# A change to a kernel

A Trainium2 kernel in raw Bass. Each change is traced through the code before it is run; then its result is given, and at the end why.

## The inputs

From the reference program:

~~~python
kernel_name = 'mk_conv_attn_hybrid_d2_conv_nchw128_r2_78ef41'
_drawn_inputs = setup_inputs
def setup_inputs(seed: int=0):
    np.random.seed(seed)
    _w = jnp.asarray
    def _rec_inputs():
        import jax
        import jax.numpy as jnp
        _gk = jax.random.key(seed)
        x = -0.0005207 + 1.001 * jax.random.normal(jax.random.fold_in(_gk, 1), (4, 64, 32, 32), jnp.float32)
        return x
    x = _rec_inputs()
    def _L0_conv_setup():
        import jax, jax.numpy as jnp
        import numpy as np
        B, C, H, W = (4, 64, 32, 32)
        MEDIA_C = 32
        key = jax.random.key(seed)
        ks = jax.random.split(key, 5)
        return {'x': jax.random.normal(ks[0], (B, C, H, W), dtype=jnp.float32), 'wq': jax.random.normal(ks[1], (MEDIA_C, C), dtype=jnp.float32) * (1.0 / np.sqrt(C)), 'wk': jax.random.normal(ks[2], (MEDIA_C, C), dtype=jnp.float32) * (1.0 / np.sqrt(C)), 'wv': jax.random.normal(ks[3], (MEDIA_C, C), dtype=jnp.float32) * (1.0 / np.sqrt(C)), 'wo': jax.random.normal(ks[4], (C, MEDIA_C), dtype=jnp.float32) * (1.0 / np.sqrt(MEDIA_C))}
    _L0_conv_all = _L0_conv_setup()
    _L0_conv_in = {k: v for k, v in _L0_conv_all.items() if k in ('wq', 'wk', 'wv', 'wo')}
    del _L0_conv_all
    def _L1_attn_setup():
        import jax, jax.numpy as jnp
        import numpy as np
        key = jax.random.key(seed)
        inputs = jax.random.normal(key, (4, 2048, 64), dtype=jnp.float32)
        return {'inputs': inputs}
    _L1_attn_all = _L1_attn_setup()
    _L1_attn_in = {k: v for k, v in _L1_attn_all.items() if k in ()}
    del _L1_attn_all
    def _L1_ffn_setup():
        import jax, jax.numpy as jnp
        import numpy as np
        B, N, D, C, E, K = (8, 4096, 64, 64, 8, 2)
        key = jax.random.key(seed)
        k0, k1, k2 = jax.random.split(key, 3)
        x = jax.random.normal(k0, (B, N, D), dtype=jnp.float32)
        router_w = jax.random.normal(k1, (D, E), dtype=jnp.float32) * 0.05
        router_b = jnp.zeros((E,), dtype=jnp.float32)
        expert_w = jax.random.normal(k2, (E, D, C), dtype=jnp.float32) * (1.0 / np.sqrt(D))
        expert_b = jnp.zeros((E, C), dtype=jnp.float32)
        return {'x': x, 'router_w': router_w, 'router_b': router_b, 'expert_w': expert_w, 'expert_b': expert_b}
    _L1_ffn_all = _L1_ffn_setup()
    _L1_ffn_in = {k: v for k, v in _L1_ffn_all.items() if k in ('router_w', 'router_b', 'expert_w', 'expert_b')}
    del _L1_ffn_all
    return {'x': x, 'L0_conv_wq': _L0_conv_in['wq'], 'L0_conv_wk': _L0_conv_in['wk'], 'L0_conv_wv': _L0_conv_in['wv'], 'L0_conv_wo': _L0_conv_in['wo'], 'L1_ffn_router_w': _L1_ffn_in['router_w'], 'L1_ffn_router_b': _L1_ffn_in['router_b'], 'L1_ffn_expert_w': _L1_ffn_in['expert_w'], 'L1_ffn_expert_b': _L1_ffn_in['expert_b']}
def setup_inputs(seed=0):
    import zlib
    import numpy as np
    out = dict(_drawn_inputs(seed))
    spreads = {'L1_ffn_router_b': (0.0, 0.1), 'L1_ffn_expert_b': (0.0, 0.274)}
    factors = {}
    for name, (base, spread) in spreads.items():
        noise = np.random.default_rng([zlib.crc32(name.encode()), seed]).standard_normal(out[name].shape)
        drawn = base * np.exp(spread * noise) if base else spread * noise
        out[name] = jnp.asarray(drawn.astype(out[name].dtype))
    for name, factor in factors.items():
        out[name] = (out[name] * factor).astype(out[name].dtype)
    return out
~~~

## The kernel

This version passes the check below. Parts that the changes do not touch are left out, as marked.

~~~python
from contextlib import ExitStack
import concourse.bass as bass
from concourse import mybir
ALU = mybir.AluOpType
ACT = mybir.ActivationFunctionType
AX = mybir.AxisListType
F32 = mybir.dt.float32
F32R = mybir.dt.float32r
F16 = mybir.dt.float16
P = 128
B, C, N, M, E = 4, 64, 1024, 32, 8
CHUNK = 512
T = N // P
EPS = 1e-5
ONE = M
ROW = 3 * M
ROOT_C = float(C) ** 0.5
SHIFT = float(C) / 2
RING = 3
DEEP = 4
def per_tile(name, b):
    return [(f"{name}{t}", b) for t in range(T)]
HEAD = [("w3", 0), ("q", 0), ("k", 0), ("vx", 0)] + per_tile("mx", 0) + [("q", 1), ("k", 1), ("vx", 1), ("mr", 0)]
FIRST = [("st0", 0), ("st1", 0), ("mx0", 1), ("st2", 0), ("mx1", 1), ("st3", 0), ("mx2", 1), ("mx3", 1), ("st4", 0),
         ("mx4", 1), ("st5", 0), ("mx5", 1), ("st6", 0), ("mx6", 1), ("st7", 0), ("mx7", 1), ("mr", 1), ("po", 0)]
SECOND = [("st0", 1), ("st1", 1), ("st2", 1), ("q", 2), ("st3", 1), ("k", 2), ("st4", 1), ("vx", 2), ("st5", 1),
          ("uT", 0), ("mx0", 2), ("st6", 1), ("mx1", 2), ("st7", 1), ("mx2", 2)]
THIRD = [("s0", 0), ("mx3", 2), ("s1", 0), ("po", 1), ("mx4", 2), ("s2", 0), ("q", 3), ("s3", 0), ("mx5", 2),
         ("k", 3), ("s4", 0), ("mx6", 2), ("s5", 0), ("uT", 1), ("mx7", 2), ("s6", 0), ("vx", 3), ("s7", 0),
         ("mr", 2), ("mx0", 3), ("mx1", 3)]
FOURTH = [("st0", 2), ("st1", 2), ("mx2", 3), ("st2", 2), ("st3", 2), ("mx3", 3), ("st4", 2), ("st5", 2), ("wT", 0),
          ("st6", 2), ("st7", 2), ("rt", 0), ("mx4", 3)]
FIFTH = [("s0", 1), ("s1", 1), ("mx5", 3), ("po", 2), ("s2", 1), ("s3", 1), ("mx6", 3), ("s4", 1), ("e0", 0),
         ("s5", 1), ("uT", 2), ("mx7", 3), ("e1", 0), ("s6", 1), ("e2", 0), ("s7", 1), ("mr", 3), ("e3", 0)]
SIXTH = [("st0", 3), ("st1", 3), ("st2", 3), ("st3", 3), ("yT", 0), ("st4", 3), ("st5", 3), ("wT", 1), ("st6", 3),
         ("st7", 3), ("rt", 1)]
SEVENTH = [("s0", 2), ("s1", 2), ("po", 3), ("s2", 2), ("s3", 2), ("e0", 1), ("s4", 2), ("e1", 1), ("s5", 2),
           ("uT", 3), ("e2", 1), ("s6", 2), ("e3", 1), ("s7", 2)]
EIGHTH = [("s0", 3), ("s1", 3), ("s2", 3), ("s3", 3), ("yT", 1), ("s4", 3), ("s5", 3), ("wT", 2), ("s6", 3),
          ("rt", 2), ("s7", 3), ("e0", 2)]
TAIL = [("e1", 2), ("e2", 2), ("wT", 3), ("e3", 2), ("rt", 3), ("e0", 3), ("e1", 3), ("e2", 3), ("e3", 3)]
ORDER = HEAD + FIRST + SECOND + THIRD + FOURTH + FIFTH + SIXTH + SEVENTH + EIGHTH + TAIL
PLACE = {use: (n % RING, n) for n, use in enumerate(ORDER)}
def chunk(h):
    return slice(h * CHUNK, (h + 1) * CHUNK)
def col(tile):
    return (tile % 2) * CHUNK + (tile // 2) * P
def build(nc, x, wq, wk, wv, wo, rw, rb, ew, eb, out):
    ctx = ExitStack()
    with ctx:
        def sb(name, shape, dt=F32):
            return ctx.enter_context(nc.sbuf_tensor(name, shape, dt))
        def sem(name):
            return ctx.enter_context(nc.semaphore(name))
        def two(name, shape, dt=F32):
            return [sb(f"{name}_{n}", shape, dt) for n in range(2)]
# ... lines 57 to 62 left out
        ramp = sb("ramp", [P, T, E])
        w3 = sb("w3", [ROW, 2, C])
        wo4 = sb("wo4", [C, 4, M])
        w1 = sb("w1", [P, 2, 3, M], F32R)
        w2 = sb("w2", [P, 2, 3, M], F32R)
        vx1 = sb("vx1", [P, M + C], F32R)
# ... lines 69 to 78 left out
        tile_mask = sb("tile_mask", [T * E, T])
        xin = sb("xin", [P, B, N])
        xst = two("xst", [P, N], F32R)
        qst = two("qst", [P, N], F32R)
# ... lines 83 to 120 left out
        pick2 = sb("pick2", [P, T, E])
        gm = sb("gm", [P, 7, T])
        gate_t = sb("gate_t", [T * E, P])
        prod = sb("prod", [P, T // 2, E, 2, C])
        half = sb("half", [P, E // 2, 2, C])
        quart = sb("quart", [P, E // 4, 2, C])
        ysum = sb("ysum", [P, T, C])
        ybias = sb("ybias", [P, T, C])
        yres = sb("yres", [P, T, C])
        y = sb("y", [P, T, C])
        ring = ctx.enter_context(nc.psum_tensor("ring", [P, RING, 2, CHUNK], F32))
        acc1 = ctx.enter_context(nc.psum_tensor("acc1", [P, CHUNK], F32))
        acc2 = ctx.enter_context(nc.psum_tensor("acc2", [P, CHUNK], F32))
        sum2 = [acc2, acc2, acc2, acc1]
        gates_at = [acc1, acc1, acc2, acc2]
        s_fill = sem("ring_filled")
        s_const = sem("const_ready")
        s_filler = sem("filler_ready")
        s_pool = sem("pool_step")
        s_shift = sem("shift_ready")
        s_w3 = sem("w3_loaded")
        s_wol = sem("wo_loaded")
        s_ew = sem("experts_loaded")
        s_x = [sem(f"x_loaded{b}") for b in range(B)]
        s_wr1 = sem("weights_rounded")
        s_wts = sem("weights_split")
        s_woT = sem("wo_turned")
        s_wblk = sem("wo_blk_ready")
        s_er = sem("experts_rounded")
        s_es = sem("experts_split")
        s_xr = sem("x_rounded")
        s_xs = sem("x_split")
        s_qr = sem("q_rounded")
        s_kr = sem("k_rounded")
        s_qk0 = sem("chunk_projected")
        s_qs = sem("q_split")
        s_ks = sem("k_split")
        s_vx = sem("v_and_x_ready")
        s_mx = sem("rowmax_ready")
        s_nm = sem("negmax_split")
        s_mrow = sem("maxrow_ready")
        s_p1 = sem("probs1_ready")
        s_av1 = sem("agg_summed")
        s_agg = sem("agg_ready")
        s_po = sem("projection_read")
        s_t1 = sem("tok1_step")
        s_tk1 = sem("tok1_ready")
# ... lines 168 to 209 left out
        def release(name, b):
            table = {"w3": (s_wts, 3), "q": (s_qs, b + 2), "k": (s_ks, b + 2), "vx": (s_vx, 2 * b + 2),
                     "mr": (s_mrow, 2 * b + 2), "po": (s_po, b + 1), "uT": (s_z, 2 * b + 2),
                     "wT": (s_ws, b + 1), "rt": (s_lg, b + 1), "yT": (s_ob, b + 1)}
            if name in table:
                return table[name]
            family, at = {"mx": s_mx, "st": s_p1, "s": s_p2, "e": s_prod}[name[:-1]], int(name[-1])
            return family, (T // 2 if name[0] == "e" else T) * b + at + 1
        def filled(engine, name, b):
            buf, n = PLACE[(name, b)]
            engine.wait_ge(s_fill, n + 1)
            return ring[:, buf]
        def flat(buf):
            return buf.rearrange("p a n -> p (a n)")
        class Steps:
            def __init__(self, engine, s, per_image, b):
                self.engine, self.s, self.per, self.base, self.n = engine, s, per_image, b * per_image, 0
            def then(self, instruction):
                self.n += 1
                instruction.then_inc(self.s, 1)
                self.engine.wait_ge(self.s, self.base + self.n)
            def end(self):
                assert self.n == self.per, (self.n, self.per)
        block = ctx.enter_context(nc.Block())
        @block.sync
        def _(sp):
            def load_x(b):
                for h in range(2):
                    sp.dma_start(xin[h * C:(h + 1) * C, b, :], x[b].rearrange("c h w -> c (h w)")).then_inc(s_x[b], 16)
            load_x(0)
            for n, w in enumerate((wq, wk, wv)):
                sp.dma_start(w3[n * M:(n + 1) * M, :, :], w.unsqueeze(1).to_broadcast([M, 2, C])).then_inc(s_w3, 16)
            sp.wait_ge(s_const, 1)
            for h in range(2):
                sp.dma_start(wo4[:, 2 * h, :], wo).then_inc(s_wol, 16)
            load_x(1)
            for h in range(2):
                sp.dma_start(e_in[h * C:(h + 1) * C, :, :], ew.rearrange("e d c -> d e c")).then_inc(s_ew, 16)
                sp.dma_start(r_in[h * C:(h + 1) * C, :], rw).then_inc(s_ew, 16)
            sp.dma_start(rb_all[:, :], rb.rearrange("(a e) -> a e", a=1).to_broadcast([P, E])).then_inc(s_ew, 16)
            for t in range(T):
                sp.dma_start(eb_in[t * E:(t + 1) * E, :], eb).then_inc(s_ew, 16)
            for b in range(2, B):
                load_x(b)
            flat_out = out.rearrange("b c h w -> (b c) (h w)")
            for b in range(B - 1):
                sp.wait_ge(s_ob, b + 1)
                for h in range(2):
                    sp.dma_start(flat_out[b * C:(b + 1) * C, chunk(h)], ob[b % 2][h * C:(h + 1) * C, :]).then_inc(s_out[b % 2], 16)
            b = B - 1
            for half_sum in range(2):
                sp.wait_ge(s_ob, B + half_sum)
                lo, hi = half_sum * CHUNK // 2, (half_sum + 1) * CHUNK // 2
                for h in range(2):
                    sp.dma_start(flat_out[b * C:(b + 1) * C, h * CHUNK + lo:h * CHUNK + hi],
                                 ob[b % 2][h * C:(h + 1) * C, lo:hi]).then_inc(s_out[b % 2], 16)
            sp.wait_ge(s_out[0], 2 * 32)
            sp.wait_ge(s_out[1], 3 * 32)
        @block.gpsimd
        def _(pool):
# ... lines 270 to 297 left out
            def rstd(b, s_ve, s_rs, sm):
                pool.wait_ge(s_ve, b + 1)
                pool.tensor_tensor(sm[:, 3, :], sm[:, 2, :], minus_half[:, :], ALU.pow).then_inc(s_rs, 1)
                pool.wait_ge(s_rs, b + 1)
            def split_x(b):
                pool.wait_ge(s_xr, b + 2)
                first = xst[b % 2][C:P, :]
                pool.tensor_tensor(first, xin[C:P, b, :], first.bitcast(F32), ALU.subtract).then_inc(s_xs, 1)
                pool.wait_ge(s_xs, b + 2)
            def sum_pair(b, g):
                pool.wait_ge(s_prod, (T // 2) * b + g + 1)
                p = prod[:, g]
                pool.tensor_tensor(half[:, :, :, :], p[:, 0:E // 2], p[:, E // 2:E], ALU.add).then_inc(s_half, 1)
                pool.wait_ge(s_half, (T // 2) * b + g + 1)
                pool.tensor_tensor(quart[:, :, :, :], half[:, 0:E // 4], half[:, E // 4:E // 2], ALU.add).then_inc(s_tree, 1)
                pool.wait_ge(s_tree, ((T // 2) * b + g) * 2 + 1)
                pool.tensor_tensor(ysum[:, 2 * g:2 * g + 2, :], quart[:, 0], quart[:, 1], ALU.add).then_inc(s_tree, 1)
                pool.wait_ge(s_tree, ((T // 2) * b + g) * 2 + 2)
            def residual(b):
                pool.tensor_tensor(yres[:, :, :], ysum[:, :, :], tok2[b % 2][:, :, :], ALU.add).then_inc(s_pool, 1)
                pool.wait_ge(s_pool, 7 + b)
                pool.wait_ge(s_gbs, b + 1)
                if b:
                    pool.wait_ge(s_ob, b)
                pool.tensor_tensor(y[:, :, :], yres[:, :, :], ybias[:, :, :], ALU.add).then_inc(s_y, 1)
            def experts(b):
                for g in range(T // 2):
                    sum_pair(b, g)
                residual(b)
# ... lines 327 to 341 left out
            for b, pairs in ((2, (1, 2, 3)), (3, (0, 1, 2))):
                for n, g in enumerate(pairs):
                    pool.wait_ge(s_prod, (T // 2) * b + g + 1)
                    pool.tensor_tensor(prod[:, g, 0:E // 2], prod[:, g, 0:E // 2], prod[:, g, E // 2:E],
                                       ALU.add).then_inc(s_half, 1)
        @block.tensor
        def _(pe):
            taken = iter(range(len(ORDER)))
            def take(name, b):
                buf, n = PLACE[(name, b)]
                assert n == next(taken), (name, b)
                if n >= RING:
                    pe.wait_ge(*release(*ORDER[n - RING]))
                return ring[:, buf]
            def project_qk(name, b):
                which = "qk".index(name)
                buf = take(name, b)
                if b:
                    pe.wait_ge(s_xs, b + 2)
                for h in range(2):
                    if b == 0 and which == 0:
                        pe.wait_ge(s_xs, h + 1)
                    rows = xst[b % 2][:, h * CHUNK:(h + 1) * CHUNK]
                    pe.matmul(buf[0:ROW, h, :], w1[:, which].rearrange("p r m -> p (r m)"), rows, start=True, stop=False)
                    mm = pe.matmul(buf[0:ROW, h, :], w2[:, which].rearrange("p r m -> p (r m)"), rows, start=False, stop=True)
                    if b == 0 and h == 0:
                        mm.then_inc(s_qk0, 1)
                mm.then_inc(s_fill, 1)
            def project_v(b):
                buf = take("vx", b)
                for tile in range(T):
                    toks = xst[b % 2][:, col(tile):col(tile) + P]
                    o = (tile % 4) * (M + C)
                    pe.matmul(buf[:, tile // 4, o:o + M + C], toks, vx1[:, :], start=True, stop=False)
                    mm = pe.matmul(buf[:, tile // 4, o:o + M + C], toks, vx2[:, :], start=False, stop=True)
                mm.then_inc(s_fill, 1)
            def max_scores(b, tile):
                buf = take(f"mx{tile}", b)
                if tile == 0:
                    pe.wait_ge(s_qs, b + 2)
                    pe.wait_ge(s_ks, b + 2)
                home = b % 2
                for h in range(2):
                    mm = pe.matmul(buf[:, h, :], kst[home][0:ROW, col(tile):col(tile) + P],
                                   qst[home][0:ROW, h * CHUNK:(h + 1) * CHUNK], start=True, stop=True)
                mm.then_inc(s_fill, 1)
            def max_row(b):
                buf = take("mr", b)
                pe.wait_ge(s_nm, 2 * (b + 1))
                for tile in range(T):
                    c = col(tile)
                    mm = pe.matmul(flat(buf)[0:ROW + 2, c:c + P], nmax[:, tile, :], ident_r[:, :], start=True, stop=True)
                mm.then_inc(s_fill, 1)
            def scores1(b, j):
                buf = take(f"st{j}", b)
                if j == 0:
                    pe.wait_ge(s_mrow, 2 * (b + 1))
                home = b % 2
                for h in range(2):
                    mm = pe.matmul(buf[:, h, :], qst[home][0:ROW + 2, col(j):col(j) + P],
                                   kst[home][0:ROW + 2, h * CHUNK:(h + 1) * CHUNK], start=True, stop=True)
                mm.then_inc(s_fill, 1)
            def weigh(acc, stationary, prob, j, s_p, s_sum, b):
                pe.wait_ge(s_p, T * b + j + 1)
                for h in range(2):
                    mm = pe.matmul(acc[h * C:(h + 1) * C, :], stationary[:, j, :], prob[:, j % DEEP, h * CHUNK:(h + 1) * CHUNK],
                                   start=(j == 0), stop=(j == T - 1))
                if j == T - 1:
                    mm.then_inc(s_sum, 1)
            def weigh1(b, j):
                if j == 0 and b:
                    pe.wait_ge(s_agg, b)
                if j == 0 and b == 3:
                    pe.wait_ge(s_gbs, 1)
                weigh(acc1, val[b % 2], prob1, j, s_p1, s_av1, b)
            def weigh2(b, j):
                if j == 0 and b == 0:
                    pe.wait_ge(s_wblk, 2)
                if j == 0 and b in (1, 2):
                    pe.wait_ge(s_oT, b)
                if j == 0 and b == 3:
                    pe.wait_ge(s_gbs, 2)
                weigh(sum2[b], u[b % 2], prob2, j, s_p2, s_av2, b)
            def weigh_pair1(b, j):
                weigh1(b, j)
                weigh1(b, j + 1)
            def weigh_pair2(b, j):
                weigh2(b, j)
                weigh2(b, j + 1)
            def project_out(b):
                buf = take("po", b)
                pe.wait_ge(s_agg, b + 1)
                if b == 0:
                    pe.wait_ge(s_wblk, 2)
                for t in range(4):
                    o = (t % 2) * 2 * (C + 1)
                    mm = pe.matmul(buf[:, t // 2, o:o + 2 * (C + 1)], agg[:, t * P:(t + 1) * P],
                                   wo_blk[:, :, :].rearrange("p h c -> p (h c)"), start=True, stop=True)
                mm.then_inc(s_fill, 1)
            def u_transposed(b):
                buf = take("uT", b)
                pe.wait_ge(s_uh, b + 1)
                pe.wait_ge(s_u, b + 1)
                for which in (1, 0):
                    for tile in range(T):
                        c = col(tile)
                        mm = pe.transpose(buf[:, which, :].bitcast(F16)[:, c:c + P],
                                          uhl[:, tile, which:which + 2, :].rearrange("p a c -> p (a c)"), ident_h[:, :])
                    if which:
                        mm.then_inc(s_uT, 1)
                mm.then_inc(s_fill, 1)
            def scores2(b, j):
                buf = take(f"s{j}", b)
                if j == 0:
                    pe.wait_ge(s_z, 2 * (b + 1))
                straight, swapped = zst[b % 2], zsw[b % 2]
                z = straight[:, col(j):col(j) + P]
                for h in range(2):
                    pe.matmul(buf[:, h, :], z, straight[:, h * CHUNK:(h + 1) * CHUNK], start=True, stop=False)
                    mm = pe.matmul(buf[:, h, :], z, swapped[:, h * CHUNK:(h + 1) * CHUNK], start=False, stop=True)
                mm.then_inc(s_fill, 1)
            def y_transposed(b):
                buf = take("yT", b)
                pe.wait_ge(s_y, b + 1)
                y_flat = y[:, :, :].rearrange("p t c -> p (t c)")
                for t in range(4):
                    mm = pe.transpose(buf[:, 0, t * P:(t + 1) * P], y_flat[:, t * P:(t + 1) * P], ident[:, :])
                mm.then_inc(s_fill, 1)
            def att2_transposed(b):
                pe.wait_ge(s_att2, b + 1)
                for t in range(4):
                    mm = pe.transpose(sum2[b][:, t * P:(t + 1) * P], att2[:, t * P:(t + 1) * P], ident[:, :])
                mm.then_inc(s_o, 1)
            def w_transposed(b):
                buf = take("wT", b)
                pe.wait_ge(s_w, b + 1)
                w_flat = wn[:, :, :].rearrange("p t c -> p (t c)")
                for g in range(T // 2):
                    mm = pe.transpose(buf[:, 0, g * P:(g + 1) * P], w_flat[:, g * P:(g + 1) * P], ident[:, :])
                mm.then_inc(s_fill, 1)
            def route(b):
                buf = take("rt", b)
                pe.wait_ge(s_ws, b + 1)
                if b == 0:
                    pe.wait_ge(s_es, 4)
                for g in range(T // 2):
                    where = buf[:, 0, g * 4 * E:(g + 1) * 4 * E]
                    both = r_blk[:, :, :, :].rearrange("p h a e -> p (h a e)")
                    pe.matmul(where, w_hi[b % 2][:, g * P:(g + 1) * P], both, start=True, stop=False)
                    mm = pe.matmul(where, w_lo[b % 2][:, g * P:(g + 1) * P], both, start=False, stop=True)
                mm.then_inc(s_fill, 1)
            def experts(b, g):
                buf = take(f"e{g}", b)
                products = [(w, e) for w in (w_hi[b % 2], w_lo[b % 2]) for e in (e1, e2)]
                for n, (w, e) in enumerate(products):
                    for h in range(2):
                        rows = slice(h * C, (h + 1) * C)
                        mm = pe.matmul(buf[:, h, :], w[rows, g * P:(g + 1) * P], e[rows, :], start=(n == 0), stop=(n == 3))
                mm.then_inc(s_fill, 1)
            def gates_transposed(b):
                if gates_at[b] is acc1:
                    pe.wait_ge(s_agg, b + 3)
                else:
                    pe.wait_ge(s_oT, 3)
                pe.wait_ge(s_gate, b + 1)
                pe.transpose(gates_at[b][:, 0:P], gate[b % 2][:, :, :].rearrange("p t e -> p (t e)"), ident[:, :]).then_inc(s_gT, 1)
            def expert_bias(b):
                pe.wait_ge(s_gt, b + 1)
                pe.matmul(gates_at[b][:, :], gate_t[:, :], eb_blk[:, :, :].rearrange("p t c -> p (t c)"),
                          start=True, stop=True).then_inc(s_gb, 1)
            def start_sums(b, tiles, bank):
                for t in tiles:
                    pe.matmul(bank[:, t % len(tiles) * P:(t % len(tiles) + 1) * P],
                              tok2[b % 2][:, 2 * t:2 * t + 2, :].rearrange("p h c -> p (h c)"), ident[:, :],
                              start=(t == tiles[0]), stop=False)
                for t in tiles:
                    pe.matmul(bank[:, t % len(tiles) * P:(t % len(tiles) + 1) * P],
                              eb_blk[:, 2 * t:2 * t + 2, :].rearrange("p h c -> p (h c)"), gate_t[:, :],
                              start=False, stop=False)
            def add_experts(b, t, n, where, last):
                for e in range(n):
                    mm = pe.matmul(where, prod[:, t, e].rearrange("p h c -> p (h c)"), ident[:, :],
                                   start=False, stop=(last and e == n - 1))
                mm.then_inc(s_sums, 1)
            def keep_clock(n, bank=acc1):
                for _ in range(n):
                    pe.matmul(bank[:, :], filler[:, 0:P], filler[:, :], start=True, stop=True)
            pe.wait_ge(s_filler, 1)
            keep_clock(9)
            buf = take("w3", 0)
            pe.wait_ge(s_const, 2)
            pe.wait_ge(s_w3, 3 * 16)
            pe.transpose(buf[:, 0, 0:ROW], w3[:, :, :].rearrange("p a c -> p (a c)"), ident[0:ROW, 0:ROW]).then_inc(s_fill, 1)
            keep_clock(2)
            pe.wait_ge(s_wts, 3)
            project_qk("q", 0)
            project_qk("k", 0)
            project_v(0)
            for tile in range(T):
                max_scores(0, tile)
                if tile >= RING - 1:
                    keep_clock(2)
            pe.wait_ge(s_wol, 2 * 16)
            pe.transpose(acc2[:, 0:C], wo4[:, :, :].rearrange("p a m -> p (a m)"), ident[0:C, 0:C]).then_inc(s_woT, 1)
            project_qk("q", 1)
            project_qk("k", 1)
            project_v(1)
            max_row(0)
            keep_clock(4)
            scores1(0, 0)
            scores1(0, 1)
            max_scores(1, 0)
            scores1(0, 2)
            weigh_pair1(0, 0)
            max_scores(1, 1)
            scores1(0, 3)
            max_scores(1, 2)
            max_scores(1, 3)
            scores1(0, 4)
            weigh_pair1(0, 2)
            max_scores(1, 4)
            scores1(0, 5)
            max_scores(1, 5)
            scores1(0, 6)
            weigh_pair1(0, 4)
            max_scores(1, 6)
            scores1(0, 7)
            max_scores(1, 7)
            weigh_pair1(0, 6)
            max_row(1)
            project_out(0)
            scores1(1, 0)
# ... lines 574 to 580 left out
            weigh_pair1(1, 2)
            project_v(2)
            scores1(1, 5)
            u_transposed(0)
            max_scores(2, 0)
            scores1(1, 6)
            weigh_pair1(1, 4)
            max_scores(2, 1)
            scores1(1, 7)
            max_scores(2, 2)
            scores2(0, 0)
            weigh_pair1(1, 6)
            max_scores(2, 3)
            scores2(0, 1)
            project_out(1)
            max_scores(2, 4)
            scores2(0, 2)
            weigh_pair2(0, 0)
            project_qk("q", 3)
            scores2(0, 3)
            max_scores(2, 5)
            project_qk("k", 3)
            scores2(0, 4)
            weigh_pair2(0, 2)
            max_scores(2, 6)
            scores2(0, 5)
            u_transposed(1)
            max_scores(2, 7)
            scores2(0, 6)
            weigh_pair2(0, 4)
            project_v(3)
            scores2(0, 7)
            max_row(2)
            max_scores(3, 0)
            max_scores(3, 1)
            weigh_pair2(0, 6)
            scores1(2, 0)
            scores1(2, 1)
            att2_transposed(0)
            max_scores(3, 2)
            scores1(2, 2)
            weigh_pair1(2, 0)
            scores1(2, 3)
            max_scores(3, 3)
            scores1(2, 4)
            weigh_pair1(2, 2)
# ... lines 627 to 631 left out
            route(0)
            max_scores(3, 4)
            scores2(1, 0)
            weigh_pair1(2, 6)
            scores2(1, 1)
            max_scores(3, 5)
            project_out(2)
            scores2(1, 2)
            gates_transposed(0)
            weigh_pair2(1, 0)
            scores2(1, 3)
            max_scores(3, 6)
            expert_bias(0)
            scores2(1, 4)
# ... lines 646 to 648 left out
            u_transposed(2)
            max_scores(3, 7)
            experts(0, 1)
            scores2(1, 6)
            weigh_pair2(1, 4)
            experts(0, 2)
            scores2(1, 7)
            max_row(3)
            experts(0, 3)
            weigh_pair2(1, 6)
# ... lines 659 to 746 left out
        def _(act):
            def round_x(b):
                act.wait_ge(s_x[b], 32)
                act.activation(xst[b % 2][:, :], xin[:, b, :], ACT.Copy).then_inc(s_xr, 1)
            def round_q(b):
                act.activation(qst[b % 2][0:ROW, :], flat(filled(act, "q", b))[0:ROW, :], ACT.Copy).then_inc(s_qr, 1)
            def round_k(b):
                act.activation(kst[b % 2][0:ROW, :], flat(filled(act, "k", b))[0:ROW, :], ACT.Copy).then_inc(s_kr, 1)
            def values(b):
                buf = filled(act, "vx", b)
                b4 = buf[:, :, 0:4 * (M + C)].rearrange("p a (t c) -> p a t c", c=M + C)
                act.activation(val[b % 2][:, :, 0:M].rearrange("p (a t) c -> p a t c", a=2), b4[:, :, :, 0:M],
                               ACT.Copy).then_inc(s_vx, 1)
                if b >= 2:
                    act.wait_ge(s_tk1, b - 1)
                act.activation(xt[b % 2][:, :, :].rearrange("p (a t) c -> p a t c", a=2), b4[:, :, :, M:M + C],
                               ACT.Copy).then_inc(s_vx, 1)
            def max_row(b):
                buf = filled(act, "mr", b)
                act.activation(kst[b % 2][ROW:ROW + 2, 0:CHUNK], buf[ROW:ROW + 2, 0, :], ACT.Copy).then_inc(s_mrow, 1)
            def exp1(b, j):
                act.activation(prob1[:, j % DEEP, :], flat(filled(act, f"st{j}", b)), ACT.Exp).then_inc(s_p1, 1)
            def exp2(b, j):
                act.activation(prob2[:, j % DEEP, :], flat(filled(act, f"s{j}", b)), ACT.Exp, bias=shift[:, :],
                               accum_out=rsum2[b % 2][:, j:j + 1]).then_inc(s_p2, 1)
            def copy_agg(b):
                act.wait_ge(s_av1, b + 1)
                act.activation(agg[:, :], acc1[:, :], ACT.Copy).then_inc(s_agg, 1)
            def copy_att2(b):
                act.wait_ge(s_av2, b + 1)
                act.activation(att2[:, :], sum2[b][:, :], ACT.Copy).then_inc(s_att2, 1)
            def copy_high(b):
                act.wait_ge(s_un, b + 1)
                act.activation(uhl[:, :, 2, :], u[b % 2][:, :, :], ACT.Copy).then_inc(s_uh, 1)
            def stack_swapped(b):
                buf, _ = PLACE[("uT", b)]
                act.wait_ge(s_uT, b + 1)
                act.activation(zsw[b % 2][:, :], ring[:, buf, 1, :].bitcast(F16), ACT.Copy).then_inc(s_z, 1)
            def round_w(b):
                act.activation(w_hi[b % 2][:, :], filled(act, "wT", b)[:, 0, :], ACT.Copy).then_inc(s_wr, 1)
            def gap_exp(b):
                act.wait_ge(s_gap, b + 1)
                act.activation(gm[:, 3, :], gm[:, 2, :], ACT.Exp).then_inc(s_eg, 1)
            def copy_gates(b):
                act.wait_ge(s_gT, b + 1)
                act.activation(gate_t[:, :], gates_at[b][0:T * E, 0:P], ACT.Copy).then_inc(s_gt, 1)
            def copy_bias(b):
                act.wait_ge(s_gb, b + 1)
                if b:
                    act.wait_ge(s_y, b)
                act.activation(ybias[:, :, :].rearrange("p t c -> p (t c)"), gates_at[b][:, :], ACT.Copy).then_inc(s_gbs, 1)
            def result(b):
                buf = filled(act, "yT", b)
                if b >= 2:
                    act.wait_ge(s_out[b % 2], 32)
                act.activation(ob[b % 2][:, :], buf[:, 0, :], ACT.Copy).then_inc(s_ob, 1)
            act.wait_ge(s_x[0], 32)
            for h in range(2):
                act.activation(xst[0][:, chunk(h)], xin[:, 0, chunk(h)], ACT.Copy).then_inc(s_xr, 1)
            buf = filled(act, "w3", 0)
            for r in range(3):
                act.activation(w1[:, :, r, :], buf[:, 0, 0:2 * M].rearrange("p (a m) -> p a m", a=2), ACT.Copy).then_inc(s_wr1, 1)
            act.activation(vx1[:, 0:M], buf[:, 0, 2 * M:3 * M], ACT.Copy).then_inc(s_wr1, 1)
            for name, dst, s_rounded in (("q", qst[0], s_qr), ("k", kst[0], s_kr)):
                k, used = PLACE[(name, 0)]
                for h in range(2):
                    if h == 0:
                        act.wait_ge(s_qk0, 1 if name == "q" else 2)
                    else:
                        act.wait_ge(s_fill, used + 1)
                    act.activation(dst[0:ROW, chunk(h)], ring[0:ROW, k, h, :], ACT.Copy).then_inc(s_rounded, 1)
            act.wait_ge(s_const, 3)
            values(0)
            round_x(1)
            round_q(1)
            round_k(1)
            values(1)
            max_row(0)
            for j in range(3):
                exp1(0, j)
            round_x(2)
            exp1(0, 3)
            act.wait_ge(s_ew, (5 + T) * 16)
            act.activation(e1[:, :], e_in[:, :, :].rearrange("p e c -> p (e c)"), ACT.Copy).then_inc(s_er, 1)
            act.wait_ge(s_const, 5)
            for h in range(2):
                rows = slice(h * C, (h + 1) * C)
                act.activation(r_blk[rows, h, 0, :], r_in[rows, :], ACT.Copy).then_inc(s_er, 1)
            exp1(0, 4)
            exp1(0, 5)
            round_x(3)
            exp1(0, 6)
            exp1(0, 7)
            copy_agg(0)
            max_row(1)
            exp1(1, 0)
            exp1(1, 1)
            round_q(2)
            exp1(1, 2)
            exp1(1, 3)
            round_k(2)
            exp1(1, 4)
            copy_high(0)
            values(2)
            exp1(1, 5)
            stack_swapped(0)
# ... lines 853 to 865 left out
            exp2(0, 6)
            values(3)
            exp2(0, 7)
            max_row(2)
            copy_att2(0)
            exp1(2, 0)
# ... lines 872 to 889 left out
            exp2(1, 7)
            max_row(3)
            copy_att2(1)
            exp1(3, 0)
# ... lines 894 to 930 left out
            act.wait_ge(s_sums, 4)
            act.activation(ob[0][:, :], acc1[:, :], ACT.Copy).then_inc(s_ob, 1)
            copy_gates(3)
            b = B - 1
            act.wait_ge(s_out[b % 2], 32)
            act.wait_ge(s_sums, 6)
            act.activation(ob[b % 2][:, 0:CHUNK // 2], acc1[:, 0:CHUNK // 2], ACT.Copy).then_inc(s_ob, 1)
            act.wait_ge(s_sums, 8)
            act.activation(ob[b % 2][:, CHUNK // 2:CHUNK], acc2[:, 0:CHUNK // 2], ACT.Copy).then_inc(s_ob, 1)
        @block.vector
        def _(dve):
            def wide(a, n):
                return a.unsqueeze(2).to_broadcast([P, T, n])
            def split_q(b):
                dve.wait_ge(s_qr, b + 2)
                lo = qst[b % 2][M:2 * M, :]
                dve.tensor_tensor(lo, flat(filled(dve, "q", b))[M:2 * M, :], lo.bitcast(F32), ALU.subtract).then_inc(s_qs, 1)
            def split_k(b):
                dve.wait_ge(s_kr, b + 2)
                lo = kst[b % 2][2 * M:3 * M, :]
                dve.tensor_tensor(lo, flat(filled(dve, "k", b))[2 * M:3 * M, :], lo.bitcast(F32), ALU.subtract).then_inc(s_ks, 1)
            def row_max(b, tile):
                dve.tensor_reduce(rowmax[:, tile:tile + 1], flat(filled(dve, f"mx{tile}", b)), AX.X, ALU.max).then_inc(s_mx, 1)
            def negate_max(b):
                dve.wait_ge(s_mx, T * (b + 1))
                hi = nmax[:, :, ROW:ROW + 1]
                rm = rowmax[:, :].unsqueeze(2)
                dve.tensor_scalar(hi, rm, -1.0, None, ALU.mult).then_inc(s_nm, 1)
                dve.wait_ge(s_nm, 2 * b + 1)
                dve.scalar_tensor_tensor(out=nmax[:, :, ROW + 1:ROW + 2], in0=rm, scalar=-1.0, in1=hi.bitcast(F32),
                                         op0=ALU.mult, op1=ALU.subtract).then_inc(s_nm, 1)
            def max_row(b):
                buf = filled(dve, "mr", b)
                dve.tensor_copy(kst[b % 2][ROW:ROW + 2, CHUNK:N], buf[ROW:ROW + 2, 1, :]).then_inc(s_mrow, 1)
            def tokens1(b):
                buf = filled(dve, "po", b)
                po = buf[:, :, 0:4 * (C + 1)].rearrange("p a (t c) -> p a t c", c=C + 1)
                r4 = rinv1[:, :].rearrange("p (a t) -> p a t", a=2).unsqueeze(3)
                dve.reciprocal(r4, po[:, :, :, C:C + 1]).then_inc(s_t1, 1)
                dve.wait_ge(s_t1, b + 1)
                dve.tensor_tensor(tdiv[:, :, :].rearrange("p (a t) c -> p a t c", a=2), po[:, :, :, 0:C],
                                  r4.to_broadcast([P, 2, 4, C]), ALU.mult).then_inc(s_po, 1)
                dve.wait_ge(s_po, b + 1)
                dve.wait_ge(s_vx, 2 * b + 2)
                dve.tensor_tensor(tok1[b % 2][:, :, :], tdiv[:, :, :], xt[b % 2][:, :, :], ALU.add).then_inc(s_tk1, 1)
            def norm_stats(tok, s_tok, stats, sm, cen, s_ln, s_ve, s_cen, b):
                dve.wait_ge(s_tok, b + 1)
                ln = Steps(dve, s_ln, 3, b)
                for tile in range(T):
                    last = dve.bn_stats(stats[:, tile, :], tok[:, tile, :])
                ln.then(last)
                mean_e, var_e, mean_o, var_o = (stats[:, :, k] for k in (1, 2, 4, 5))
# ... lines 983 to 992 left out
            def stats_of_1(b):
                norm_stats(tok1[b % 2], s_tk1, stats1, sm1, cen1, s_ln1, s_ve1, s_cen1, b)
            def stats_of_2(b):
                norm_stats(tok2[b % 2], s_tk2, stats2, sm2, cen2, s_ln2, s_ve2, s_cen2, b)
            def normalize1(b):
                own = u[b % 2]
                dve.wait_ge(s_cen1, b + 1)
                dve.wait_ge(s_rs1, b + 1)
                dve.tensor_tensor(own[:, :, :], cen1[:, :, :], wide(sm1[:, 3, :], C), ALU.mult).then_inc(s_un, 1)
                dve.wait_ge(s_un, b + 1)
                dve.tensor_copy(uhl[:, :, 0, :], own[:, :, :]).then_inc(s_uh1, 1)
                dve.wait_ge(s_uh1, b + 1)
                dve.tensor_tensor(uhl[:, :, 1, :], own[:, :, :], uhl[:, :, 0, :], ALU.subtract).then_inc(s_u, 1)
            def stack_u(b):
                buf = filled(dve, "uT", b)
                dve.tensor_copy(zst[b % 2][:, :], buf[:, 0, :].bitcast(F16)).then_inc(s_z, 1)
            def tokens2(b):
                if b < B - 1:
                    dve.wait_ge(s_p2, T * (b + 1))
                    dve.reciprocal(rinv2[:, :], rsum2[b % 2][:, :]).then_inc(s_t2, 1)
                dve.wait_ge(s_t2, b + 1)
                dve.wait_ge(s_o, b + 1)
                dve.tensor_tensor(odiv[:, :, :], sum2[b][:, :].rearrange("p (t c) -> p t c", c=C), wide(rinv2[:, :], C),
                                  ALU.mult).then_inc(s_oT, 1)
                dve.wait_ge(s_oT, b + 1)
                if b >= 2:
                    dve.wait_ge(s_y, b - 1)
                dve.tensor_tensor(tok2[b % 2][:, :, :], odiv[:, :, :], tok1[b % 2][:, :, :], ALU.add).then_inc(s_tk2, 1)
            def normalize2(b):
                dve.wait_ge(s_cen2, b + 1)
                dve.wait_ge(s_rs2, b + 1)
                dve.tensor_tensor(wn[:, :, :], cen2[:, :, :], wide(sm2[:, 3, :], C), ALU.mult).then_inc(s_w, 1)
            def split_w(b):
                buf, _ = PLACE[("wT", b)]
                dve.wait_ge(s_wr, b + 1)
                dve.tensor_tensor(w_lo[b % 2][:, :], ring[:, buf, 0, :], w_hi[b % 2][:, :].bitcast(F32),
                                  ALU.subtract).then_inc(s_ws, 1)
            def top2(b):
# ... lines 1031 to 1033 left out
                dve.tensor_tensor(lg_1[:, :, :], parts[:, :, 0, :],
                                  rb_all[:, :].unsqueeze(1).to_broadcast([P, T, E]), ALU.add).then_inc(s_lg1, 1)
                dve.wait_ge(s_lg1, b + 1)
                dve.tensor_tensor(lg[:, :, :], parts[:, :, 1, :], lg_1[:, :, :], ALU.add).then_inc(s_lg, 1)
                dve.wait_ge(s_lg, b + 1)
                top = Steps(dve, s_top, 9, b)
                dve.tensor_copy(landing[:, :], lg[:, 0, 0:1])
                for tile in range(T):
                    last = dve.max(top8[:, tile, :], lg[:, tile, :])
                top.then(last)
                dve.tensor_tensor(gm[:, 2, :], top8[:, :, 1], top8[:, :, 0], ALU.subtract).then_inc(s_gap, 1)
                both = lg[:, :, :].unsqueeze(1).to_broadcast([P, 2, T, E])
                top.then(dve.tensor_tensor(cand[:, :, :, :], both, top8[:, :, 0:2].rearrange("p t n -> p n t").unsqueeze(3)
                                           .to_broadcast([P, 2, T, E]), ALU.is_equal))
                top.then(dve.tensor_tensor(cand[:, :, :, :], cand[:, :, :, :],
                                           ramp[:, :, :].unsqueeze(1).to_broadcast([P, 2, T, E]), ALU.mult))
                top.then(dve.tensor_reduce(gm[:, 0, :], cand[:, 0, :, :], AX.X, ALU.max))
                top.then(dve.tensor_tensor(pick1[:, :, :], cand[:, 0, :, :], wide(gm[:, 0, :], E), ALU.is_equal))
# ... lines 1052 to 1062 left out
                dve.tensor_tensor(own[:, 0:T, :], pick1[:, :, :], pick2[:, :, :], ALU.add).then_inc(s_gate, 1)
            def weigh_experts(b, g):
                buf = filled(dve, f"e{g}", b)
                if g == 0:
                    dve.wait_ge(s_gate, b + 1)
                if b in (1, 2):
                    dve.wait_ge(s_half, (T // 2) * (b - 1) + g + 1)
                if b == 3:
                    dve.wait_ge(s_sums, g + 1)
                gates = gate[b % 2][:, 2 * g:2 * g + 2, :].unsqueeze(3).to_broadcast([P, 2, E, C])
                dve.tensor_tensor(prod[:, g].rearrange("p e h c -> p h e c"), buf.rearrange("p h (e c) -> p h e c", c=C),
                                  gates, ALU.mult).then_inc(s_prod, 1)
            dve.memset(filler[:, :], 1.0).then_inc(s_filler, 1)
            dve.wait_ge(s_const, 2)
            dve.tensor_copy(ident_r[:, :], ident[:, :])
            dve.tensor_tensor(vx1[:, M:M + C], ident[:, 0:C], ident[:, C:P], ALU.add).then_inc(s_wts, 1)
            dve.memset(shift[:, :], -SHIFT).then_inc(s_shift, 1)
            def split_x0(h):
                dve.wait_ge(s_xr, h + 1)
                lo = xst[0][C:P, chunk(h)]
                dve.tensor_tensor(lo, xin[C:P, 0, chunk(h)], lo.bitcast(F32), ALU.subtract).then_inc(s_xs, 1)
            split_x0(0)
            buf = filled(dve, "w3", 0)
            dve.wait_ge(s_wr1, 4)
            dve.tensor_tensor(w2[:, :, :, :], buf[:, 0, 0:2 * M].rearrange("p (a m) -> p a m", a=2).unsqueeze(2)
                              .to_broadcast([P, 2, 3, M]), w1[:, :, :, :].bitcast(F32), ALU.subtract).then_inc(s_wts, 1)
            dve.memset(vx2[:, M:M + C].bitcast(F32), 0.0)
            dve.tensor_tensor(vx2[:, 0:M], buf[:, 0, 2 * M:3 * M], vx1[:, 0:M].bitcast(F32), ALU.subtract).then_inc(s_wts, 1)
            split_x0(1)
            for name, dst, rows, s_rounded, s_split in (("q", qst[0], slice(M, 2 * M), s_qr, s_qs),
                                                        ("k", kst[0], slice(2 * M, 3 * M), s_kr, s_ks)):
                k, _ = PLACE[(name, 0)]
                for h in range(2):
                    dve.wait_ge(s_rounded, h + 1)
                    lo = dst[rows, chunk(h)]
                    dve.tensor_tensor(lo, ring[rows, k, h, :], lo.bitcast(F32), ALU.subtract).then_inc(s_split, 1)
            for tile in range(T):
                row_max(0, tile)
            dve.wait_ge(s_const, 4)
            negate_max(0)
            split_q(1)
            split_k(1)
            max_row(0)
            dve.wait_ge(s_woT, 1)
            for h in range(2):
                dve.memset(wo_blk[h * C + ONE:h * C + ONE + 1, h, C:C + 1], 1.0)
                dve.tensor_copy(wo_blk[h * C:(h + 1) * C, h, 0:C], acc2[h * C:(h + 1) * C, 0:C]).then_inc(s_wblk, 1)
            for tile in range(5):
                row_max(1, tile)
            dve.wait_ge(s_er, 3)
            dve.tensor_tensor(e2[:, :], e_in[:, :, :].rearrange("p e c -> p (e c)"), e1[:, :].bitcast(F32),
                              ALU.subtract).then_inc(s_es, 1)
            row_max(1, 5)
            for h in range(2):
                rows = slice(h * C, (h + 1) * C)
                dve.tensor_tensor(r_blk[rows, h, 1, :], r_in[rows, :], r_blk[rows, h, 0, :].bitcast(F32),
                                  ALU.subtract).then_inc(s_es, 1)
            dve.tensor_copy(ident_h[:, :], ident[:, :])
            row_max(1, 6)
            row_max(1, 7)
            negate_max(1)
            dve.tensor_copy(ident_h[:, :], ident[:, :])
            max_row(1)
            tokens1(0)
            stats_of_1(0)
            split_q(2)
            normalize1(0)
            split_k(2)
            dve.wait_ge(s_const, 5)
            dve.tensor_tensor(eb_blk[:, :, :], eb_in[:, :].unsqueeze(1).to_broadcast([T * E, T, C]),
                              tile_mask[:, :].unsqueeze(2).to_broadcast([T * E, T, C]), ALU.mult).then_inc(s_es, 1)
            stack_u(0)
            row_max(2, 0)
# ... lines 1136 to 1148 left out
            negate_max(2)
            max_row(2)
            row_max(3, 0)
            row_max(3, 1)
# ... lines 1153 to 1170 left out
            weigh_experts(0, 2)
            max_row(3)
            weigh_experts(0, 3)
            tokens2(1)
# ... lines 1175 to 1210 left out
_INS = ["x", "L0_conv_wq", "L0_conv_wk", "L0_conv_wv", "L0_conv_wo", "L1_ffn_router_w", "L1_ffn_router_b",
        "L1_ffn_expert_w", "L1_ffn_expert_b"]
def kernel(**inputs):
# ... lines 1214 to 1219 left out
    for name in _INS:
        a = _np.ascontiguousarray(inputs[name])
        arrays[f"in_{name}"] = a
        args.append(nc.dram_tensor(f"in_{name}", a.shape, _mybir.dt.from_np(a.dtype), kind="ExternalInput").ap())
    shape = inputs["x"].shape
    args.append(nc.dram_tensor("out_0", shape, _mybir.dt.float32, kind="ExternalOutput").ap())
# ... lines 1226 to 1228 left out
~~~

## The check

Each version is built for the chip and then run in the instruction-level simulator with its race detector on. The run must end, and the outputs must be finite and agree with the reference within bounds. A version can fail by a data race, a semaphore race, a deadlock, NaN or inf, wrong values, a read of memory that it has not written, or a refusal by the build. The simulator fills memory that was never written with NaN and refuses most reads of bytes that still belong to an earlier tile.

## Change 1, to the kernel above

~~~diff
--- before.py
+++ after.py
@@ -20,7 +20,8 @@
 DEEP = 4
 def per_tile(name, b):
     return [(f"{name}{t}", b) for t in range(T)]
-HEAD = [("w3", 0), ("q", 0), ("k", 0), ("vx", 0)] + per_tile("mx", 0) + [("q", 1), ("k", 1), ("vx", 1), ("mr", 0)]
+HEAD = [("w3", 0), ("q", 0), ("k", 0), ("vx", 0)] + per_tile("mx", 0)[:6] + [("vx", 1)] + per_tile("mx", 0)[6:] + [
+    ("q", 1), ("k", 1), ("mr", 0)]
 FIRST = [("st0", 0), ("st1", 0), ("mx0", 1), ("st2", 0), ("mx1", 1), ("st3", 0), ("mx2", 1), ("mx3", 1), ("st4", 0),
          ("mx4", 1), ("st5", 0), ("mx5", 1), ("st6", 0), ("mx6", 1), ("st7", 0), ("mx7", 1), ("mr", 1), ("po", 0)]
 SECOND = [("st0", 1), ("st1", 1), ("st2", 1), ("q", 2), ("st3", 1), ("k", 2), ("st4", 1), ("vx", 2), ("st5", 1),
@@ -141,6 +142,7 @@
         s_w3 = sem("w3_loaded")
         s_wol = sem("wo_loaded")
         s_ew = sem("experts_loaded")
+        s_x0 = [sem(f"x0_part_loaded{part}") for part in range(2)]
         s_x = [sem(f"x_loaded{b}") for b in range(B)]
         s_wr1 = sem("weights_rounded")
         s_wts = sem("weights_split")
@@ -236,9 +238,10 @@
             def load_x(b):
                 for h in range(2):
                     sp.dma_start(xin[h * C:(h + 1) * C, b, :], x[b].rearrange("c h w -> c (h w)")).then_inc(s_x[b], 16)
-            load_x(0)
-            for n, w in enumerate((wq, wk, wv)):
-                sp.dma_start(w3[n * M:(n + 1) * M, :, :], w.unsqueeze(1).to_broadcast([M, 2, C])).then_inc(s_w3, 16)
+            first = x[0].rearrange("c h w -> c (h w)")
+            for part in range(2):
+                for h in range(2):
+                    sp.dma_start(xin[h * C:(h + 1) * C, 0, chunk(part)], first[:, chunk(part)]).then_inc(s_x0[part], 16)
             sp.wait_ge(s_const, 1)
             for h in range(2):
                 sp.dma_start(wo4[:, 2 * h, :], wo).then_inc(s_wol, 16)
@@ -369,6 +372,8 @@
                 mm.then_inc(s_fill, 1)
             def project_v(b):
                 buf = take("vx", b)
+                if b:
+                    pe.wait_ge(s_xs, b + 2)
                 for tile in range(T):
                     toks = xst[b % 2][:, col(tile):col(tile) + P]
                     o = (tile % 4) * (M + C)
@@ -527,25 +532,28 @@
                 for _ in range(n):
                     pe.matmul(bank[:, :], filler[:, 0:P], filler[:, :], start=True, stop=True)
             pe.wait_ge(s_filler, 1)
-            keep_clock(9)
+            keep_clock(8)
             buf = take("w3", 0)
             pe.wait_ge(s_const, 2)
             pe.wait_ge(s_w3, 3 * 16)
             pe.transpose(buf[:, 0, 0:ROW], w3[:, :, :].rearrange("p a c -> p (a c)"), ident[0:ROW, 0:ROW]).then_inc(s_fill, 1)
-            keep_clock(2)
-            pe.wait_ge(s_wts, 3)
+            keep_clock(3)
+            pe.wait_ge(s_wts, 2)
             project_qk("q", 0)
             project_qk("k", 0)
+            pe.wait_ge(s_wts, 3)
             project_v(0)
-            for tile in range(T):
+            for tile in range(T - 2):
                 max_scores(0, tile)
-                if tile >= RING - 1:
+                if RING - 1 <= tile < T - 3:
                     keep_clock(2)
+            project_v(1)
+            for tile in range(T - 2, T):
+                max_scores(0, tile)
             pe.wait_ge(s_wol, 2 * 16)
             pe.transpose(acc2[:, 0:C], wo4[:, :, :].rearrange("p a m -> p (a m)"), ident[0:C, 0:C]).then_inc(s_woT, 1)
             project_qk("q", 1)
             project_qk("k", 1)
-            project_v(1)
             max_row(0)
             keep_clock(4)
             scores1(0, 0)
@@ -800,13 +808,17 @@
                 if b >= 2:
                     act.wait_ge(s_out[b % 2], 32)
                 act.activation(ob[b % 2][:, :], buf[:, 0, :], ACT.Copy).then_inc(s_ob, 1)
-            act.wait_ge(s_x[0], 32)
-            for h in range(2):
+            def round_x0(h):
+                act.wait_ge(s_x0[h], 32)
                 act.activation(xst[0][:, chunk(h)], xin[:, 0, chunk(h)], ACT.Copy).then_inc(s_xr, 1)
+            for n, w in enumerate((wq, wk, wv)):
+                act.dma_start(w3[n * M:(n + 1) * M, :, :], w.unsqueeze(1).to_broadcast([M, 2, C])).then_inc(s_w3, 16)
+            round_x0(0)
             buf = filled(act, "w3", 0)
-            for r in range(3):
-                act.activation(w1[:, :, r, :], buf[:, 0, 0:2 * M].rearrange("p (a m) -> p a m", a=2), ACT.Copy).then_inc(s_wr1, 1)
+            act.activation(w1[:, :, :, :], buf[:, 0, 0:2 * M].rearrange("p (a m) -> p a m", a=2).unsqueeze(2)
+                           .to_broadcast([P, 2, 3, M]), ACT.Copy).then_inc(s_wr1, 1)
             act.activation(vx1[:, 0:M], buf[:, 0, 2 * M:3 * M], ACT.Copy).then_inc(s_wr1, 1)
+            round_x0(1)
             for name, dst, s_rounded in (("q", qst[0], s_qr), ("k", kst[0], s_kr)):
                 k, used = PLACE[(name, 0)]
                 for h in range(2):
@@ -818,9 +830,9 @@
             act.wait_ge(s_const, 3)
             values(0)
             round_x(1)
+            values(1)
             round_q(1)
             round_k(1)
-            values(1)
             max_row(0)
             for j in range(3):
                 exp1(0, j)
@@ -1083,12 +1095,12 @@
                 dve.tensor_tensor(lo, xin[C:P, 0, chunk(h)], lo.bitcast(F32), ALU.subtract).then_inc(s_xs, 1)
             split_x0(0)
             buf = filled(dve, "w3", 0)
-            dve.wait_ge(s_wr1, 4)
+            dve.wait_ge(s_wr1, 2)
             dve.tensor_tensor(w2[:, :, :, :], buf[:, 0, 0:2 * M].rearrange("p (a m) -> p a m", a=2).unsqueeze(2)
                               .to_broadcast([P, 2, 3, M]), w1[:, :, :, :].bitcast(F32), ALU.subtract).then_inc(s_wts, 1)
+            split_x0(1)
             dve.memset(vx2[:, M:M + C].bitcast(F32), 0.0)
             dve.tensor_tensor(vx2[:, 0:M], buf[:, 0, 2 * M:3 * M], vx1[:, 0:M].bitcast(F32), ALU.subtract).then_inc(s_wts, 1)
-            split_x0(1)
             for name, dst, rows, s_rounded, s_split in (("q", qst[0], slice(M, 2 * M), s_qr, s_qs),
                                                         ("k", kst[0], slice(2 * M, 3 * M), s_kr, s_ks)):
                 k, _ = PLACE[(name, 0)]
@@ -1101,8 +1113,8 @@
             dve.wait_ge(s_const, 4)
             negate_max(0)
             split_q(1)
+            max_row(0)
             split_k(1)
-            max_row(0)
             dve.wait_ge(s_woT, 1)
             for h in range(2):
                 dve.memset(wo_blk[h * C + ONE:h * C + ONE + 1, h, C:C + 1], 1.0)
~~~

### Trace

1. The hunks, in order.
 - `HEAD`: ("vx",1) moves between mx5 and mx6 of image 0. Ring slots change.
 - New semaphores `s_x0[0..1]`.
 - SP: x[0] arrives as four DMAs (two column parts, two halves) on `s_x0`. The w3 loads leave SP.
 - `project_v`: `s_xs >= b + 2` for b > 0.
 - PE head: keep_clock 8 and 3 (acc1), `s_wts` 2 before q, 3 before v, and `project_v(1)` after six mx tiles.
 - ACT: `round_x0(h)`, w3 DMAs, one broadcast w1 copy, `round_x0(1)` after vx1, `values(1)` before `round_q(1)`.
 - DVE: `s_wr1 >= 2`, `split_x0(1)` before the vx2 lines, `max_row(0)` before `split_k(1)`.

2. Ring numbering. The new list is w3 0, q0 1, k0 2, vx0 3, mx0..mx5 4..9, vx1 10, mx6 11, mx7 12, q1 13, k1 14, mr0 15. The length is still 16, so FIRST starts at 16 as before. PE takes w3, q0, k0, vx0, six mx, vx1, mx6, mx7, q1, k1, mr0. Every `assert n == next(taken)` holds; the wo transpose uses acc2 and takes no slot.

3. Do the release waits name the right consumer?
 - vx1 (slot 1) follows mx3: s_mx >= 4.
 - mx6 (slot 2) follows mx4: s_mx >= 5.
 - mx7 (slot 0) follows mx5: s_mx >= 6.
 - q1 (slot 1) follows vx1: s_vx >= 4, both increments of `values(1)`.
 - k1 (slot 2) follows mx6: s_mx >= 7.
 - mr0 (slot 0) follows mx7: s_mx >= 8.
 - st0 (slot 1) follows q1: s_qs >= 3.
 - st1 (slot 2) follows k1: s_ks >= 3.
 - mx0 of image 1 (slot 0) follows mr0: s_mrow >= 2.
 Readers compute their slot from `PLACE` and wait for n + 1, so they move too. `split_q` and `split_k` wait for the ACT rounding first, so two engines do not read one bank together, and release covers both readers.

4. x[0] loading. Each part has two DMAs of 16, and `act.wait_ge(s_x0[h], 32)` is the full sum. The Trainium skill (DMA page) states that only the full increment means the data landed; parts have separate semaphores, so part 1 cannot fill part 0's count. DVE reads `xin[C:P, 0, chunk(h)]` only after `s_xr >= h + 1`, which ACT raises after its own wait. Does a printed line still wait on `s_x[0]`? The only users are `round_x(b)` with printed calls b = 1, 2, 3, and the old wait was removed. Pool lines are left out, so an unseen use cannot be checked there.

5. w3 loads on ACT. Three DMAs put 32 partitions each into rows 0..95, s_w3 reaches 48, and PE waits 48 before the transpose. They stand before ACT's first wait, so nothing can hold them back. A plain copy from ACT is allowed by the Trainium skill's DMA page. The names `wq, wk, wv` are arguments of `build`.

6. The w1 copy. Source: `[P,2,M]` with a zero-step axis gives `[P,2,3,M]`, steps 32, 0, 1. Destination: w1 is `[P,2,3,M]`. That is a partition dim and three free dims, the same pattern DVE uses for w2, and `values` has three free dims on ACT as well. The transpose wrote all 128 partitions, since w3's (a c) is 128. Increments of s_wr1 are now w1 = 1 and vx1 = 2, and DVE waits 2, so both are complete before w2 and vx2 are formed.

7. Is anything lost by `s_wts >= 2` before q? DVE increments: vx1's identity part 1, w2 2, vx2 3. At 2, w2 is written, and w1 was complete before it. q0 and k0 write slots 1 and 2, while DVE may still read slot 0's bank for vx2. Different banks. vx0 reuses slot 0 and both its `take` and the new wait need 3; at 3, vx1 is also complete. `project_v(0)` reads all of xst[0]; PE has already waited `s_xs` 2 in q0's second half.

8. A cycle at the head? DVE's `split_x0(1)` now comes before the third s_wts. It needs s_xr 2, from ACT `round_x0(1)`, which needs only s_x0[1] and the preceding w3 copies (s_fill 1). PE reaches the w3 transpose without s_xs. q0's first half needs s_wts 2 and s_xs 1; its second half s_xs 2. ACT's q copy waits for s_qk0 after `round_x0(1)`. No loop.

9. `project_v(1)` moved forward. It needs s_xs 3. Pool's `split_x(1)` waits s_xr 3, raised by ACT `round_x(1)`, which follows `values(0)`. `values(0)` needs s_fill 4, reached before any mx, and s_const 3. ACT then stands in `values(1)` until s_fill 11. PE gets there with s_mx >= 4; DVE's row_max loop only follows mx fills. So it drains: q1 gets s_vx 4, then k1, then mr0. The call site of `split_x(1)` on pool is left out; the printed dependencies demand nothing later than s_xr 3. The s_xs counter mixes DVE (1, 2) and pool (3), but s_xr 3 is raised only after vx0, which follows PE's wait for s_xs 2, so increments are ordered.

10. DVE `max_row(0)` before `split_k(1)`. It needs s_fill 16, that is PE's `max_row(0)`. PE before it: q1 (s_vx 4, s_xs 3), k1 (s_mx 7), mr0 (s_mx 8, s_nm 2). `negate_max(0)` has run earlier on DVE. `split_q(1)` needs ACT `round_q(1)`, reached after `values(1)`. Nothing on PE through mr0 needs s_ks 3; st1 does, and `split_k(1)` follows with s_kr 3 from `round_k(1)`. mr0's halves are read by ACT from one bank and by DVE from the other, before mx0 of image 1 waits s_mrow 2.

11. Overwrites of xst. PE's last read of xst[1] for image 1 is now k1, not vx1. `round_x(3)` comes after ACT's `round_k(1)`, which waited s_fill 15, so q1, k1 and vx1 are all finished. `round_x(2)` on xst[0] follows `values(0)`. Pool's in-place split waits on s_xr, hence after. For b = 2, 3 the added s_xs wait repeats one already met in `project_qk`.

12. Clock filler. `keep_clock` writes acc1, first read after `weigh1` restarts it with start=True; the changed counts (8, 3, tiles 2..4) leave no reader exposed. val[1] and xt[1] written by `values(1)` have no earlier users.

13. Weighing. No printed line yields a fault. The riskiest new access is `project_v(1)` reading xst[1] early, closed by `pe.wait_ge(s_xs, b + 2)`; the changed last reader of xst[1] is closed by `round_k(1)` before `round_x(3)`. The remaining doubt is the unseen pool code: an `s_x[0]` wait or the position of `split_x(1)`. A pass is forecast.

Verdict before the run: it passes the check (chance of passing: 89 in 100).

### Result

The version passed the check. It also gave the right result on a Trainium2 chip.

## Why change 1 passed

A near version failed with a data race:

~~~text
RaceCondition: Single-core race (core 0)
READ(xst_1) without proper synchronization with prior op WRITE(xst_1) which is Activation instruction #14, but this READ is only synchronized with Activation instructions through #13.
Prior Instruction I-1443 : ACT Activation wait:S[x_loaded1]>=32 out=[dt.float32r@xst_1_set:[[1024, 128], [1, 1024]]] in=[dt.float32@xin_set+1024:[[4096, 128], [1, 1024]], 0, 1, 0] func=ActivationFunctionType.Copy  update:S[x_rounded]++1
[cut]
~~~

From that version to this one:

~~~diff
--- before.py
+++ after.py
@@ -373,4 +373,6 @@
             def project_v(b):
                 buf = take("vx", b)
+                if b:
+                    pe.wait_ge(s_xs, b + 2)
                 for tile in range(T):
                     toks = xst[b % 2][:, col(tile):col(tile) + P]
~~~

The weakest place is `project_v(1)`, moved in front of `project_qk("q", 1)`. In the kernel before the change, the `if b: pe.wait_ge(s_xs, b + 2)` inside `project_qk` ran on PE first, so `project_v(1)` read `xst[1]` under a wait already met. Moved forward, `project_v(1)` is PE's first reader of `xst[1]`, and its only other wait, in `take("vx", 1)`, is for mx3 of image 0: `s_mx >= 4`. That says nothing of `round_x(1)`.

The line that keeps it right is the added `pe.wait_ge(s_xs, b + 2)`, for b = 1 a wait for 3. The third `s_xs` comes from Pool's `split_x(1)`, which itself waits `s_xr >= 3`, raised by ACT's `round_x(1)`. One wait thus covers the ACT write of all of `xst[1]` and Pool's overwrite of rows C to P.

The near version lacks exactly that wait. Its message names the read of `xst_1` against ACT instruction #14, which waits `x_loaded1` and increments `x_rounded`: `round_x(1)`. The read was synchronized only through #13. The printed part of the message does not show the reader; the two versions differ only in PE's wait in `project_v`, which places it at PE's matmuls in `project_v(1)`. The rule comes from the message and the code: the reader needs a wait that follows the write.

The trace in hindsight. Steps 9 and 13 decided it: both rest on `pe.wait_ge(s_xs, b + 2)`, and the near run shows what its absence does. Step 9's "s_xr 3 is raised only after vx0, which follows PE's wait for s_xs 2, so increments are ordered" holds, since q0's second half waits `s_xs` 2 before vx0. Steps 4, 9 and 13 rested partly on left-out Pool lines; the pass settles that no unseen wait on `s_x[0]` and no position of `split_x(1)` stopped the run. The chip result came out right as well.

To carry over. When a read is moved ahead of the instruction whose wait had covered it on the same engine, check that the moved read still comes behind a wait that covers the last writer of those bytes.
